# A change to a kernel

A Trainium2 kernel in raw Bass. Each change is traced through the code before it is run; then its result is given, and at the end why.

## The inputs

The reference program's inputs, by name, type and shape:

~~~text
L0_attn_hidden_states: float32 [4, 1024, 256]
L0_attn_in_proj_w: float32 [256, 1024]
L0_attn_conv_w: float32 [512, 4]
L0_attn_conv_b: float32 [512]
L0_attn_x_proj_w: float32 [512, 96]
L0_attn_dt_proj_w: float32 [64, 512]
L0_attn_dt_bias: float32 [512]
L0_attn_A_log: float32 [512, 16]
L0_attn_D_param: float32 [512]
L0_attn_out_proj_w: float32 [512, 256]
L0_ffn_gate_w: float32 [8, 256]
L0_ffn_gate_b: float32 [8]
L0_ffn_w1: float32 [8, 256, 512]
L0_ffn_b1: float32 [8, 512]
L0_ffn_w2: float32 [8, 512, 256]
L0_ffn_b2: float32 [8, 256]
L1_attn_Wqa: float32 [256, 64]
L1_attn_Wqb: float32 [64, 256]
L1_attn_Wkva: float32 [256, 32]
L1_attn_Wkvb: float32 [32, 128]
L1_attn_Wout: float32 [256, 256]
L1_attn_bout: float32 [256]
L1_ffn_gate_w: float32 [256, 8]
L1_ffn_w1: float32 [8, 256, 1024]
L1_ffn_w2: float32 [8, 1024, 256]
~~~

## The kernel

This version passes the check below. Parts that the changes do not touch are left out, as marked.

~~~python
from contextlib import ExitStack
import numpy as np
import concourse.bass as bass
from concourse import mybir
F32 = mybir.dt.float32
BF16 = mybir.dt.bfloat16
I32 = mybir.dt.int32
ALU = mybir.AluOpType
ACT = mybir.ActivationFunctionType
AX = mybir.AxisListType.X
P = 128
BANK = 512
BATCH, SEQ, DM = 4, 1024, 256
TOK = BATCH * SEQ
NT = TOK // P
TPB = SEQ // P
KC = DM // P
LN_EPS = 1e-5
DI, NST, NTAP, RANK = 512, 16, 4, 64
MT = DI // P
NBC = 2 * NST
XD = RANK + NBC
class Names:
    def __init__(self, nc, ctx, stage):
        self.nc, self.ctx, self.stage = nc, ctx, stage
    def sb(self, name, shape, dt=F32):
        return self.ctx.enter_context(self.nc.sbuf_tensor(f"{self.stage}_{name}", shape, dt))
    def sem(self, name):
        return self.nc.alloc_semaphore(name=f"{self.stage}_{name}")
# ... lines 30 to 42 left out
def layernorm_transpose(nc, stage, g, xnT, xn_all, load_from=None, rows_to=None, zero=(), ahead=()):
    with ExitStack() as ctx:
# ... lines 45 to 55 left out
        X, PS, ident = g["X"], g["PS"], g["ident"]
        block = ctx.enter_context(nc.Block())
        QT, HT = NT // 4, NT // 2
        CHAIN = 9
        @block.sync
        def _(sp):
            if not g["ident_loaded"]:
                g["ident_loaded"] = True
                sp.dma_start(ident[:, :], g["c_ident"]).then_inc(g["ident_in"], 16)
            if load_from is not None:
                rows = load_from.rearrange("b (t p) c -> p (b t) c", p=P)
                for i in range(4):
                    sp.dma_start(X[:, i * QT:(i + 1) * QT, :], rows[:, i * QT:(i + 1) * QT, :]).then_inc(x_in[i], 16)
# ... lines 69 to 92 left out
        def _(dve):
            def chain(half):
                at = slice(half * HT, (half + 1) * HT)
# ... lines 96 to 104 left out
                dve.tensor_scalar(var[:, at], var[:, at], 1.0 / DM, LN_EPS, ALU.mult, ALU.add).then_inc(small, 1)
# ... lines 106 to 113 left out
            for half in range(2):
                for i in (2 * half, 2 * half + 1):
                    if load_from is not None:
                        dve.wait_ge(x_in[i], 16)
                    four_at_a_time(dve, i * QT, (i + 1) * QT,
                                   lambda t: dve.bn_stats(stats[:, t, :], X[:, t, :]).then_inc(stats_done, 1))
                chain(half)
            dve.wait_ge(small, 2 * CHAIN)
            def normalise_odd(pair):
                t = 2 * pair + 1
                dve.tensor_scalar(xn_all[:, t, :], X[:, t, :], rstd[:, bass.ds(t, 1)], nmr[:, bass.ds(t, 1)],
# ... lines 125 to 131 left out
        def _(act):
            for half in range(2):
                at = slice(half * HT, (half + 1) * HT)
# ... lines 135 to 137 left out
                def normalise(i):
                    t = half * HT + (half + 1) * i
                    act.activation(xn_all[:, t, :], X[:, t, :], ACT.Identity, scale=rstd[:, bass.ds(t, 1)],
# ... lines 141 to 146 left out
        def _(pe):
            pe.wait_ge(g["ident_in"], 16)
            for pair in range(NT // 2):
# ... lines 150 to 156 left out
                for z in range(2):
                    for k in range(KC):
                        mm = pe.transpose(PS[:, pair % 4, (z * KC + k) * P:(z * KC + k + 1) * P],
                                          xn_all[:, 2 * pair + z, k * P:(k + 1) * P], ident[:, :])
                mm.then_inc(xnT_psum, 1)
CH = 512
NCH = TOK // CH
HB = SEQ // CH
def front_weights(n, g):
# ... lines 166 to 170 left out
    loads = Loads(n, "front", [(w_in[:, :, :], g["w_in"].rearrange("(k p) n -> p k n", p=P)),
                               (w_x[:, :, 0:NBC], g["w_x"][:, RANK:XD].rearrange("(m p) n -> p m n", p=P)),
                               (w_x[:, :, NBC:XD], g["w_x"][:, 0:RANK].rearrange("(m p) n -> p m n", p=P)),
                               (w_dt[NBC:XD, :], g["w_dt"]),
# ... lines 175 to 178 left out
def mamba_front(nc, g, xnT, bc_parts, dram, weights, ahead):
    with ExitStack() as ctx:
        n = Names(nc, ctx, "front")
        PS = g["PS"]
        w_in, w_x, w_dt, taps, cbias, loads = weights
        XS = 4
        xpad = n.sb("xpad", [P, MT, NTAP - 1 + SEQ])
        conv = n.sb("conv", [P, MT, CH])
        xc = n.sb("xc", [P, XS, MT, CH])
        zs = n.sb("zs", [P, 2, MT, CH])
        xd = n.sb("xd", [XD + 1, 2, CH])
        bc_rest = n.sb("bc_rest", [NBC, CH])
        bc_mid = n.sb("bc_mid", [NBC, CH], BF16)
# ... lines 192 to 224 left out
        def _(sp):
            ahead.start(sp)
            def chunk_of(name, c):
                h = c % HB
                return dram[name][c // HB, :, :, h * CH:(h + 1) * CH].rearrange("m p t -> p m t")
            for q in STEPS:
# ... lines 231 to 236 left out
                if mid(q):
                    c = q - 1
                    sp.wait_ge(xd_copied, c + 1)
                    sp.dma_start(dram["bc"][:, c * CH:(c + 1) * CH], xd[0:NBC, c % 2, :]).then_inc(out_bc[c % 2], 16)
                if head(q):
                    sp.wait_ge(silu_x, MT * (q + 1))
                    sp.dma_start(chunk_of("x", q), xc[:, q % XS, :, :]).then_inc(out_x[q % XS], 16)
                    sp.wait_ge(z_done, MT * (q + 1))
                    sp.dma_start(chunk_of("z", q), zs[:, q % 2, :, :]).then_inc(out_z[q % 2], 16)
# ... lines 246 to 253 left out
        def _(pe):
# ... lines 255 to 273 left out
            def x_proj(c):
                pe.wait_ge(silu_x, MT * (c + 1))
                bank_free("xd", c, 0)
                for m in range(MT):
                    mm = pe.matmul(PS[0:XD, bank_of("xd", c, 0), :], w_x[:, m, :], xc[:, c % XS, m, :],
# ... lines 279 to 302 left out
        def _(act):
# ... lines 304 to 312 left out
            def silu_conv(q, m):
# ... lines 314 to 317 left out
                act.activation(xc[:, q % XS, m, :], conv[:, m, :], ACT.Silu).then_inc(silu_x, 1)
            def silu_z(q, m):
# ... lines 320 to 322 left out
                act.activation(zs[:, q % 2, m, :], PS[:, bank_of("z", q, m), :], ACT.Silu).then_inc(z_done, 1)
# ... lines 324 to 369 left out
        def _(dve):
# ... lines 371 to 373 left out
            dve.memset(w_dt[0:NBC, :], 0.0).then_inc(made, 1)
# ... lines 375 to 409 left out
            def split_bc(c):
                at = slice(c * CH, (c + 1) * CH)
                bc = xd[0:NBC, c % 2, :]
                dve.wait_ge(xd_copied, c + 1)
                dve.tensor_copy(bc_parts[0:NBC, at], bc).then_inc(bc_dve, 1)
                dve.wait_ge(bc_dve, 5 * c + 1)
                dve.tensor_tensor(bc_rest[:, :], bc, bc_parts[0:NBC, at], ALU.subtract).then_inc(bc_dve, 1)
                dve.wait_ge(bc_dve, 5 * c + 2)
                dve.tensor_copy(bc_mid[:, :], bc_rest[:, :]).then_inc(bc_dve, 1)
                dve.tensor_copy(bc_parts[NBC:2 * NBC, at], bc_rest[:, :]).then_inc(bc_dve, 1)
                dve.wait_ge(bc_dve, 5 * c + 4)
                dve.tensor_tensor(bc_parts[2 * NBC:3 * NBC, at], bc_rest[:, :], bc_mid[:, :],
# ... lines 422 to 431 left out
        def _(pool):
            for c in range(NCH):
# ... lines 434 to 440 left out
                for m in range(MT):
                    pool.wait_ge(dt_done, MT * c + m + 1)
                    pool.tensor_tensor(du[:, m, :], lw[:, m, :], xc[:, c % XS, m, :], ALU.mult).then_inc(du_done, 1)
def scan_weights(n, g):
    rows_of = n.sb("rows_of", [3 * NBC, NBC])
    a_neg = n.sb("a_neg", [P, MT, NST])
    d_par = n.sb("d_par", [P, MT])
    w_out = n.sb("w_out", [P, MT, DM])
    loads = Loads(n, "scan", [(a_neg[:, :, :], g["a_log"].rearrange("(m p) s -> p m s", p=P)),
                              (d_par[:, :], g["d_par"].rearrange("(m p) -> p m", p=P)),
                              (w_out[:, :, :], g["w_out"].rearrange("(m p) c -> p m c", p=P)),
                              (rows_of[:, :], g["c_rows_of"])])
    return rows_of, a_neg, d_par, w_out, loads
def mamba_scan(nc, g, bc_parts, dram, weights):
    with ExitStack() as ctx:
        n = Names(nc, ctx, "scan")
        PS, X, ident = g["PS"], g["X"], g["ident"]
        rows_of, a_neg, d_par, w_out, loads = weights
        POOL_S, ACT_S = (3, 9, 15), (1, 4, 5, 7, 10, 11, 13)
        NP, NA = len(POOL_S), len(ACT_S)
        NV = NST - NP - NA
        NHC = 3
        BY_DVE = [s for s in range(NST) if s not in POOL_S and s not in ACT_S]
        pick = n.sb("pick", [3 * NBC, NV, P], BF16)
        dt, du = n.sb("dt", [P, 2, SEQ]), n.sb("du", [P, 2, SEQ])
        xc, zs = n.sb("xc", [P, SEQ]), n.sb("zs", [P, SEQ])
        c_all = n.sb("c_all", [P, NST, SEQ])
        b_all = n.sb("b_all", [P, NP, SEQ])
        dA, h = (n.sb(x, [P, 2, SEQ]) for x in ("dA", "h"))
        dBu = n.sb("dBu", [P, SEQ])
        hC = n.sb("hC", [P, NHC, SEQ])
        yz = n.sb("yz", [P, MT, SEQ])
        bc_rows = n.sb("bc_rows", [NBC, SEQ])
        bT = n.sb("bT", [P, TPB, NA])
        duT = n.sb("duT", [P, TPB, P])
        scaled = n.sb("scaled", [P, TPB, P])
        pick_made, a_step = n.sem("pick_made"), n.sem("a_step")
        dt_in = [n.sem(f"dt_in{i}") for i in range(2)]
        xz_in = n.sem("xz_in")
        b_psum = n.sem("b_psum")
        c_in = [n.sem(f"c_in{i}") for i in range(NST)]
        b_in = [n.sem(f"b_in{i}") for i in range(NP)]
        dA_done, scanned, hC_done, summed = (n.sem(x) for x in ("dA_done", "scanned", "hC_done", "summed"))
        dve_bu, pool_bu, act_bu = n.sem("dve_bu"), n.sem("pool_bu"), n.sem("act_bu")
        bc_in, bT_psum, bT_made = n.sem("bc_in"), n.sem("bT_psum"), n.sem("bT_made")
        duT_psum, duT_made, scaled_made = n.sem("duT_psum"), n.sem("duT_made"), n.sem("scaled_made")
        y_read, yz_done = n.sem("y_read"), n.sem("yz_done")
        out_psum, out_added = n.sem("out_psum"), n.sem("out_added")
        block = ctx.enter_context(nc.Block())
        YB, OB, TB = 4, 6, 7
        LAG = 3
        HALVES = SEQ // BANK
        FIN = LAG
        OUT0 = 5
        TURN = 13
        def groups(eng, group):
            for b in range(BATCH):
                for m in range(MT):
                    group(b, m, b == 0 and m == 0, b == BATCH - 1 and m == MT - 1, b > 0 and m < 2)
        def out_step(m, s, out):
            return next(((x // 2, x % 2) for x in range(2 * TPB) if out and m * NST + s == OUT0 + x * 3 // 2), None)
        def unit(b, m, s):
            return b * (MT * NST) + m * NST + s
        def by_pool(s):
            return POOL_S.index(s) if s in POOL_S else None
        def by_act(s):
            return ACT_S.index(s) if s in ACT_S else None
        def by_dve(s):
            return s not in POOL_S and s not in ACT_S
        def dve_units(b, m, s):
            return (b * MT + m) * NV + sum(by_dve(x) for x in range(s))
        def pair_of(s):
            return PS[:, (s % 2) * HALVES:(s % 2 + 1) * HALVES, :].rearrange("p a n -> p (a n)")
        @block.sync
        def _(sp):
            def rows(r, b):
                return dram["bc"][r:r + 1, bass.ds(b * SEQ, SEQ)].to_broadcast([P, SEQ])
            def load_c(b, s):
                sp.dma_start(c_all[:, s, :], rows(NST + s, b)).then_inc(c_in[s], 16)
            def load_b(b, i):
                sp.dma_start(b_all[:, i, :], rows(POOL_S[i], b)).then_inc(b_in[i], 16)
            def load_dt(b, m, early):
                G = b * MT + m
                if not early:
                    sp.wait_ge(dA_done, NST * (G - 1))
                    sp.wait_ge(dve_bu, NV * (G - 1))
                    sp.wait_ge(pool_bu, NP * (G - 1))
                    sp.wait_ge(duT_psum, HALVES * (G - 1))
                sp.dma_start(dt[:, m % 2, :], dram["dt"][b, m, :, :]).then_inc(dt_in[m % 2], 16)
                sp.dma_start(du[:, m % 2, :], dram["du"][b, m, :, :]).then_inc(dt_in[m % 2], 16)
            def group(b, m, first, last, out):
                if not last:
                    load_dt(*((b + 1, 0) if m == MT - 1 else (b, m + 1)), first)
                if not first:
                    sp.wait_ge(yz_done, b * MT + m)
                sp.dma_start(xc[:, :], dram["x"][b, m, :, :]).then_inc(xz_in, 16)
                sp.dma_start(zs[:, :], dram["z"][b, m, :, :]).then_inc(xz_in, 16)
                if m == 0 and b < BATCH - 1:
                    sp.wait_ge(bT_psum, b + 1)
                    sp.dma_start(bc_rows[:, :], dram["bc"][:, (b + 1) * SEQ:(b + 2) * SEQ]).then_inc(bc_in, 16)
                if m == MT - 1 and not last:
                    for s in range(NST):
                        sp.wait_ge(hC_done, unit(b, m, s) + 1)
                        load_c(b + 1, s)
                        if by_pool(s) is not None:
                            sp.wait_ge(pool_bu, NP * (b * MT + m) + by_pool(s) + 1)
                            load_b(b + 1, by_pool(s))
            load_dt(0, 0, True)
            sp.dma_start(bc_rows[:, :], dram["bc"][:, 0:SEQ]).then_inc(bc_in, 16)
            load_b(0, 0)
            for s in range(NST):
                load_c(0, s)
                if s in POOL_S[:-1]:
                    load_b(0, by_pool(s) + 1)
            for b in range(BATCH):
                for m in range(MT):
                    group(b, m, b == 0 and m == 0, b == BATCH - 1 and m == MT - 1, False)
        @block.tensor
        def _(pe):
            pe.wait_ge(pick_made, NV)
            def turn_b(b):
                pe.wait_ge(bc_in, 16 * (b + 1))
                for i in range(TPB):
                    mm = pe.transpose(PS[:, TB, i * NBC:(i + 1) * NBC], bc_rows[:, i * P:(i + 1) * P], ident[0:NBC, 0:NBC])
                mm.then_inc(bT_psum, 1)
            def turn_du(b, m, half):
                G = b * MT + m
                if half == 0:
                    pe.wait_ge(dt_in[m % 2], 32 * (2 * b + m // 2 + 1))
                if m == 0 and half == 0:
                    pe.wait_ge(bT_made, b + 1)
                else:
                    pe.wait_ge(duT_made, HALVES * G + half)
                for i in range(TPB // HALVES):
                    t = half * TPB // HALVES + i
                    mm = pe.transpose(PS[:, TB, i * P:(i + 1) * P], du[:, m % 2, t * P:(t + 1) * P], ident[:, :])
                mm.then_inc(duT_psum, 1)
            def turn_scaled(b, m, s, u):
                pe.wait_ge(scanned, u - 1)
                for half in range(HALVES):
                    pe.wait_ge(scaled_made, HALVES * (NA * (b * MT + m) + by_act(s)) + half + 1)
                    for i in range(TPB // HALVES):
                        mm = pe.transpose(PS[:, (s % 2) * HALVES + half, i * P:(i + 1) * P],
                                          scaled[:, half * TPB // HALVES + i, :], ident[:, :])
                    mm.then_inc(act_bu, 1)
            def broadcast_b(b, m, s, u, first_two):
# ... lines 587 to 591 left out
                if not first_two:
                    pe.wait_ge(scanned, u - 1)
                for i in range(HALVES):
                    mm = pe.matmul(PS[:, (s % 2) * HALVES + i, :], pick[:, BY_DVE.index(s), :],
                                   bc_parts[:, bass.ds(b * SEQ + i * BANK, BANK)], start=True, stop=True)
                mm.then_inc(b_psum, 1)
            def sum_states(b, m, s):
                u = unit(b, m, s)
                if s == 0 and not (isinstance(b, int) and b == 0 and m == 0):
                    pe.wait_ge(y_read, b * MT + m)
                pe.wait_ge(hC_done, u + 1)
                for i in range(HALVES):
                    mm = pe.matmul(PS[:, YB + i, :], ident[:, :], hC[:, u % NHC, i * BANK:(i + 1) * BANK],
                                   start=s == 0, stop=s == NST - 1, skip_group_check=True)
                mm.then_inc(summed, 1)
            def out_proj(b, i, half):
                k = b * TPB + i
                if half == 0:
                    if i == 0:
                        pe.wait_ge(yz_done, MT * (b + 1))
                    if i:
                        pe.wait_ge(out_added, k)
                for m in range(half * MT // 2, (half + 1) * MT // 2):
                    mm = pe.matmul(PS[:, OB, 0:DM], yz[:, m, i * P:(i + 1) * P], w_out[:, m, :],
                                   start=m == 0, stop=m == MT - 1, skip_group_check=True)
                if half:
                    mm.then_inc(out_psum, 1)
            def group(b, m, first, last, out):
                for s in range(NST):
                    if s < NST - 1:
                        broadcast_b(b, m, s + 1, unit(b, m, s + 1), first and s == 0)
                    elif not last:
                        nb, nm = (b + 1, 0) if m == MT - 1 else (b, m + 1)
                        broadcast_b(nb, nm, 0, unit(b, m, s) + 1, False)
                    if s == TURN and m == MT - 1 and not last:
                        turn_b(b + 1)
                    if s in (TURN, TURN + 1) and not last:
                        turn_du(*((b + 1, 0) if m == MT - 1 else (b, m + 1)), s - TURN)
                    if out_step(m, s, out):
                        out_proj(b - 1, *out_step(m, s, out))
                    if s >= LAG:
                        sum_states(b, m, s - LAG)
                    elif not first:
                        pb, pm = (b, m - 1) if m else (b - 1, MT - 1)
                        sum_states(pb, pm, s - LAG + NST)
            turn_b(0)
            for half in range(HALVES):
# ... lines 639 to 649 stand in the diff
            act.activation(a_neg[:, :, :], a_neg[:, :, :], ACT.Exp).then_inc(a_step, 1)
            act.wait_ge(a_step, 2)
            def take_b(b):
                act.wait_ge(bT_psum, b + 1)
                turned = PS[:, TB, 0:TPB * NBC].rearrange("p (i r) -> p i r", i=TPB)
                for i, s in enumerate(ACT_S):
                    op = act.activation(bT[:, :, i], turned[:, :, s], ACT.Copy)
                op.then_inc(bT_made, 1)
            def take_du(b, m, half):
                act.wait_ge(duT_psum, HALVES * (b * MT + m) + half + 1)
                at = slice(half * TPB // HALVES, (half + 1) * TPB // HALVES)
                act.activation(duT[:, at, :], PS[:, TB, :].rearrange("p (i d) -> p i d", i=TPB // HALVES),
                               ACT.Copy).then_inc(duT_made, 1)
            def scale(b, m, i, first):
                k = NA * (b * MT + m) + i
                if i == 0:
                    act.wait_ge(duT_made, HALVES * (b * MT + m + 1))
                for half in range(HALVES):
                    if not (first and i == 0):
                        act.wait_ge(act_bu, HALVES * (k - 1) + half + 1)
                    for t in range(half * TPB // HALVES, (half + 1) * TPB // HALVES):
                        op = act.activation(scaled[:, t, :], duT[:, t, :], ACT.Copy, scale=bT[:, t, i:i + 1])
                    op.then_inc(scaled_made, 1)
            def group(b, m, first, last, out):
                act.wait_ge(dt_in[m % 2], 32 * (2 * b + m // 2 + 1))
                nb, nm = (b + 1, 0) if m == MT - 1 else (b, m + 1)
                for s in range(NST):
                    u = unit(b, m, s)
                    if not (first and s < 2):
                        act.wait_ge(scanned, u - 1)
                    to = dA[:, s % 2, :] if by_pool(s) is None else pair_of(s)
                    act.activation(to, dt[:, m % 2, :], ACT.Exp, scale=a_neg[:, m, s:s + 1]).then_inc(dA_done, 1)
                    if s in ACT_S[:-1]:
                        scale(b, m, by_act(s) + 1, first)
                    if last:
                        continue
                    if s == TURN and nm == 0:
                        take_b(nb)
                    if s in (TURN, TURN + 1):
                        take_du(nb, nm, s - TURN)
                    if s == TURN + 1:
                        scale(nb, nm, 0, False)
            take_b(0)
            for half in range(HALVES):
                take_du(0, 0, half)
            scale(0, 0, 0, True)
            groups(act, group)
        @block.vector
        def _(dve):
            loads.wait(dve)
            for i, s in enumerate(BY_DVE):
                dve.tensor_copy(pick[:, i, :], rows_of[:, s:s + 1].to_broadcast([3 * NBC, P])).then_inc(pick_made, 1)
            dve.wait_ge(a_step, 1)
            dve.tensor_scalar(a_neg[:, :, :], a_neg[:, :, :], -1.0, None, ALU.mult).then_inc(a_step, 1)
            def times_b(b, m, s):
                if not by_dve(s):
                    return
                dve.wait_ge(b_psum, dve_units(b, m, s) + 1)
                if s == 0:
                    dve.wait_ge(dt_in[m % 2], 32 * (2 * b + m // 2 + 1))
                dve.tensor_tensor(pair_of(s), du[:, m % 2, :], pair_of(s), ALU.mult).then_inc(dve_bu, 1)
            def scan(b, m, s, first):
                u = unit(b, m, s)
                dve.wait_ge(dA_done, u + 1)
                if by_dve(s):
                    dve.wait_ge(dve_bu, dve_units(b, m, s) + 1)
                elif by_act(s) is not None:
                    dve.wait_ge(act_bu, HALVES * (NA * (b * MT + m) + by_act(s) + 1))
                else:
                    dve.wait_ge(pool_bu, NP * (b * MT + m) + by_pool(s) + 1)
                if not (first and s < 2):
                    dve.wait_ge(hC_done, u - 1)
                decay, drive = (dA[:, s % 2, :], pair_of(s)) if by_pool(s) is None else (pair_of(s), dBu[:, :])
                dve.tensor_tensor_scan(h[:, s % 2, :], decay, drive, 0.0, ALU.mult, ALU.add).then_inc(scanned, 1)
            def take_y(b, m):
                G = b * MT + m
                dve.wait_ge(summed, NST * (G + 1))
                dve.wait_ge(xz_in, 32 * (G + 1))
                dve.scalar_tensor_tensor(out=xc[:, :], in0=xc[:, :], scalar=d_par[:, m:m + 1],
                                         in1=PS[:, YB:YB + HALVES, :].rearrange("p a n -> p (a n)"),
                                         op0=ALU.mult, op1=ALU.add).then_inc(y_read, 1)
            def gate_y(b, m):
                G = b * MT + m
                if m == 0 and not (isinstance(b, int) and b == 0):
                    dve.wait_ge(out_added, TPB * b)
                dve.wait_ge(y_read, G + 1)
                dve.tensor_tensor(yz[:, m, :], xc[:, :], zs[:, :], ALU.mult).then_inc(yz_done, 1)
            def add_out(b, i):
                k = b * TPB + i
                dve.wait_ge(out_psum, k + 1)
                dve.tensor_tensor(X[:, k, :], X[:, k, :], PS[:, OB, 0:DM], ALU.add).then_inc(out_added, 1)
            def group(b, m, first, last, out):
                before = (b, m - 1) if m else (b - 1, MT - 1)
                for s in range(NST):
                    if s == FIN and not first:
                        take_y(*before)
                    scan(b, m, s, first)
                    step = out_step(m, s, out)
                    if step and step[1]:
                        add_out(b - 1, step[0])
                    if s == (NST - 3 if before[1] == 0 else FIN) and not first:
                        gate_y(*before)
                    if s < NST - 1:
                        times_b(b, m, s + 1)
                    elif not last:
# ... lines 755 to 764 stand in the diff
                if i == 0:
                    pool.wait_ge(dt_in[m % 2], 32 * (2 * b + m // 2 + 1))
                if m == 0:
                    pool.wait_ge(b_in[i], 16 * (b + 1))
                before = unit(b, m, s) - (s - POOL_S[i - 1] if i else s + NST - POOL_S[-1])
                if not (isinstance(b, int) and b == 0 and m == 0 and i == 0):
                    pool.wait_ge(scanned, before + 1)
                pool.tensor_tensor(dBu[:, :], du[:, m % 2, :], b_all[:, i, :], ALU.mult).then_inc(pool_bu, 1)
            def group(b, m, first, last, out):
                for s in range(NST):
                    u = unit(b, m, s)
                    for i, ps in enumerate(POOL_S):
                        if s == (POOL_S[i - 1] + 1 if i else 0):
                            drive(b, m, i, ps)
                    pool.wait_ge(scanned, u + 1)
                    if m == 0:
                        pool.wait_ge(c_in[s], 16 * (b + 1))
                    if not (first and s < NHC):
                        pool.wait_ge(summed, u - NHC + 1)
                    pool.tensor_tensor(hC[:, u % NHC, :], h[:, s % 2, :], c_all[:, s, :],
                                       ALU.mult).then_inc(hC_done, 1)
            groups(pool, group)
NE = 8
CG = 4
GW = P // CG
def gate_weights(n, gate, bias=None):
    w = n.sb("gate_w", [P, KC, GW])
    bias_sb = n.sb("gate_bias", [P, NE])
    pairs = [(w[:, :, :], gate.rearrange("(k p) e -> p k e", p=P))]
    if bias is not None:
        pairs.append((bias_sb[:, :], bias[None, :].to_broadcast([P, NE])))
    return w, bias_sb, Loads(n, "gate", pairs)
def expert_probs(nc, stage, g, xnT, weights, probs):
    with ExitStack() as ctx:
        n = Names(nc, ctx, stage)
        PS, ident = g["PS"], g["ident"]
        w, bias_sb, loads = weights
# ... lines 802 to 809 left out
        def _(pe):
            loads.wait(pe)
            for r in range(ROUNDS):
                for k in range(KC):
                    for j in range(CG):
                        mm = pe.matmul(PS[j * GW:(j + 1) * GW, r, :], w[:, k, :],
                                       xnT[:, k, (r * CG + j) * CH:(r * CG + j + 1) * CH],
                                       start=k == 0, stop=k == KC - 1, skip_group_check=True)
                mm.then_inc(lt_psum, 1)
            for r in range(ROUNDS):
                pe.wait_ge(lt_copied, r + 1)
                for i in range(TC):
                    mm = pe.transpose(PS[:, 2 + r, i * P:(i + 1) * P], lt[:, r * CH + i * P:r * CH + (i + 1) * P],
                                      ident[:, :])
# ... lines 824 to 860 left out
ROW = DM + NE
def top2_weights(n, g):
    HC = HID1 // P
    w1, w2 = n.sb("w1", [P, KC, NE * HID1]), n.sb("w2", [P, HC, NE * DM])
    b1, b2 = n.sb("b1", [P, NE * HID1]), n.sb("b2", [P, NE * DM])
# ... lines 866 to 882 left out
def route_top2(nc, g, probs, ids, owner, xn_rows, x_loads, consts, ahead):
    with ExitStack() as ctx:
        n = Names(nc, ctx, "route")
        PS = g["PS"]
# ... lines 887 to 916 left out
        def _(sp):
            sp.dma_start(xn_rows[0:TOK, DM:ROW].rearrange("(t p) e -> p t e", p=P), probs[:, :, :]).then_inc(gates_out, 16)
# ... lines 919 to 922 left out
        def _(dve):
# ... lines 924 to 971 left out
            for i in range(MARK_STEPS):
                at = slice(i * TM, (i + 1) * TM)
# ... lines 974 to 1007 left out
def experts_top2(nc, g, weights, ids, owner, xn_rows, x_rows):
    with ExitStack() as ctx:
        n = Names(nc, ctx, "ffn1")
        PS, ident = g["PS"], g["ident"]
# ... lines 1012 to 1018 left out
        sum_ = n.sb("sum", [P, 2, DM])
        y = n.sb("y", [P, NX, DM])
# ... lines 1021 to 1026 left out
        XT, HB_, HT, YB = 0, 2, 4, 6
# ... lines 1028 to 1044 left out
        def _(pe):
            loads.wait(pe)
            def turn_x(i, s):
# ... lines 1048 to 1050 left out
                for k in range(KC):
                    mm = pe.transpose(PS[:, XT + s % 2, k * P:(k + 1) * P], xg[:, s, k * P:(k + 1) * P], ident[:, :])
# ... lines 1053 to 1062 left out
            def turn_h(i, s):
# ... lines 1064 to 1066 left out
                for c in range(HC):
                    mm = pe.transpose(PS[:, HT + s % 2, c * P:(c + 1) * P], hid[:, s % 2, c * P:(c + 1) * P], ident[:, :])
                mm.then_inc(hT_psum, 1)
            def down(i, s):
# ... lines 1071 to 1074 left out
                for c in range(HC):
                    mm = pe.matmul(PS[:, YB + s % 2, 0:DM], hidT[:, s % 2, c, :], w2[:, c, bass.ds(e * DM, DM)],
# ... lines 1077 to 1115 left out
        def _(dve):
# ... lines 1117 to 1124 left out
            def body(i, s, first, ahead):
# ... lines 1126 to 1129 left out
                dve.tensor_tensor(sum_[:, s % 2, :], PS[:, YB + s % 2, 0:DM], b2[:, bass.ds(e * DM, DM)], ALU.add).then_inc(biased, 1)
# ... lines 1131 to 1133 left out
                dve.tensor_scalar(y[:, s, :], sum_[:, s % 2, :], xg[:, s, bass.ds(e + DM, 1)], None, ALU.mult).then_inc(y_ready, 1)
# ... lines 1135 to 1144 left out
NH, NKV, HD = 16, 4, 16
QL, KVL = 64, 32
LOW = QL + KVL
GH = NH // NKV
NQK = NH + NKV
# ... lines 1150 to 1152 left out
def project_weights(n, g):
    w_low = n.sb("w_low", [P, KC, LOW])
    w_up = n.sb("w_up", [LOW, NH * HD + NKV * HD * 2])
    cos = n.sb("cos", [P, TPB, HD])
    sin = n.sb("sin", [P, TPB, HD // 2])
    loads = Loads(n, "proj", [(w_low[:, :, 0:QL], g["wqa"].rearrange("(k p) n -> p k n", p=P)),
                              (w_low[:, :, QL:LOW], g["wkva"].rearrange("(k p) n -> p k n", p=P)),
                              (w_up[0:QL, 0:NH * HD], g["wqb"]), (w_up[QL:LOW, NH * HD:], g["wkvb"]),
                              (w_up[0:QL, NH * HD:], g["c_zeros"][0:QL, 0:NKV * HD * 2]),
                              (w_up[QL:LOW, 0:NH * HD], g["c_zeros"][QL:LOW, :]),
# ... lines 1163 to 1165 left out
def attn_project(nc, g, xnT, v_all, q_dram, k_dram, weights, ahead):
    with ExitStack() as ctx:
        n = Names(nc, ctx, "proj")
        PS, ident = g["PS"], g["ident"]
# ... lines 1170 to 1184 left out
        LB, UB, TB = 0, 1, 3
# ... lines 1186 to 1209 left out
        def _(pe):
            loads.wait(pe)
            def step(q, s, head, tail, first):
# ... lines 1213 to 1226 left out
                if tail:
# ... lines 1228 to 1230 left out
                    for blk in range(NB3):
                        rows = rows_of_block[blk]
                        for i in range(TC):
                            mm = pe.transpose(PS[0:rows, TB + blk, i * P:(i + 1) * P],
                                              rq[:, 1 - s, i, blk * 8:blk * 8 + rows // HD, :].rearrange("p h d -> p (h d)"),
                                              ident[:, :])
# ... lines 1237 to 1239 left out
        def _(act):
            act.wait_ge(v_set, 1)
            def step(q, s, head, tail, first):
# ... lines 1243 to 1247 left out
                if head:
# ... lines 1249 to 1251 left out
                    for i in range(TC):
                        act.wait_ge(up_psum, TC * q + i + 1)
                        bank = PS[:, UB + i % 2, :]
                        kv = bank[:, NH * HD:NH * HD + NKV * HD * 2].rearrange("p (h d z) -> p h d z", h=NKV, z=2)
                        act.activation(qk[:, s, i, 0:NH, :], bank[:, 0:NH * HD].rearrange("p (h d) -> p h d", h=NH),
                                       ACT.Copy, scale=HD ** -0.5).then_inc(up_copied, 1)
                        act.activation(qk[:, s, i, NH:NQK, :], kv[:, :, :, 0], ACT.Copy).then_inc(up_copied, 1)
                        act.activation(v_all[:, q * TC + i, :, 0:HD], kv[:, :, :, 1], ACT.Copy).then_inc(up_copied, 1)
                if tail:
                    for blk in range(NB3):
# ... lines 1262 to 1265 left out
                        act.activation(parts[0:rows, 1 - s, blk, 0, :], PS[0:rows, TB + blk, :], ACT.Copy).then_inc(part_act, 1)
# ... lines 1267 to 1272 left out
        def _(dve):
            loads.wait(dve)
            def step(q, s, head, tail, first):
                if tail:
                    for blk in range(NB3):
                        rows = rows_of_block[blk]
                        dve.wait_ge(part_act, 2 * NB3 * (q - 1) + blk + 1)
                        dve.tensor_tensor(rest[0:rows, blk, :], PS[0:rows, TB + blk, :], parts[0:rows, 1 - s, blk, 0, :],
# ... lines 1281 to 1322 left out
KB = SEQ // P
# ... lines 1324 to 1326 left out
PIECES = [
    [(0, 0, 0, 4, P), (1, 0, 0, 2, 2 * P), (1, 0, 2, 2, 2 * P)] + [(t, 0, j, 1, (t + 1) * P) for t in (2, 3) for j in range(GH)],
    [(4, 0, j, 1, BANK) for j in range(GH)] + [(4, 1, 0, 4, P)] +
    [(5, 0, j, 1, BANK) for j in range(GH)] + [(5, 1, 0, 2, 2 * P), (5, 1, 2, 2, 2 * P)] +
    [(t, part, j, 1, min((t + 1) * P - part * BANK, BANK)) for t in (6, 7) for part in range(2) for j in range(GH)],
# ... lines 1332 to 1352 left out
def schedule():
# ... lines 1354 to 1356 left out
    in_order = fill + [e for unit in units for step in unit for slot in step for e in slot] + ending
    return fill, units, ending, {e: k for k, e in enumerate(in_order)}
def attention_weights(n, g):
    mask_f = n.sb("mask_f", [P, P])
    bout = n.sb("bout", [P, DM])
    loads = Loads(n, "attn", [(mask_f[:, :], g["c_mask"]),
                              (bout[:, :], g["bout"][None, :].to_broadcast([P, DM]))])
    return mask_f, bout, loads
def attention(nc, g, v_all, o_all, w_out, q_dram, k_dram, m_dram, weights):
    with ExitStack() as ctx:
        n = Names(nc, ctx, "attn")
        PS, X, ident = g["PS"], g["X"], g["ident"]
# ... lines 1369 to 1372 left out
        Q = n.sb("Q", [KM, NKV, GH, SEQ], BF16)
        K = n.sb("K", [KM, NKV, SEQ], BF16)
        pt = n.sb("pt", [P, 4, GH, BANK])
        ot = n.sb("ot", [P, SEQ])
# ... lines 1377 to 1391 left out
        NSB, ST, OB = 3, 3, 7
# ... lines 1393 to 1398 left out
        def first_column(x):
            h, kb = STEPS[x]
            return max(0, kb * P - h * BANK)
        @block.sync
        def _(sp):
            def load(w):
                b, kv = divmod(w, NKV)
                for r in range(len(QPART)):
                    rows = slice(r * HD, (r + 1) * HD)
                    sp.dma_start(Q[rows, kv, :, :],
                                 q_dram[QPART[r], kv * GH * HD:(kv + 1) * GH * HD, b * SEQ:(b + 1) * SEQ]
                                 .rearrange("(h d) t -> d h t", d=HD)).then_inc(q_in[kv], 16)
                    sp.dma_start(K[rows, kv, :], k_dram[KPART[r], kv * HD:(kv + 1) * HD, b * SEQ:(b + 1) * SEQ]
                                 ).then_inc(q_in[kv], 16)
            def send_maxima(w, h):
# ... lines 1414 to 1417 left out
                sp.dma_start(Q[KR:KM, kv, :, h * BANK:(h + 1) * BANK],
# ... lines 1419 to 1422 left out
            sp.dma_start(w_out[:, :, :], g["wout"].rearrange("(k p) c -> p k c", p=P)).then_inc(w_loaded, 16)
# ... lines 1424 to 1433 left out
        def _(pool):
            loads.wait(pool)
            for w in range(NU):
# ... lines 1437 to 1443 left out
                for t in (2 * w, 2 * w + 1):
                    pool.tensor_tensor(X[:, t, :], X[:, t, :], bout[:, :], ALU.add).then_inc(x_biased, 1)
        @block.tensor
        def _(pe):
            loads.wait(pe)
            pe.wait_ge(consts, 3)
            def maxima_scores(w, h, i, k):
# ... lines 1451 to 1454 left out
                k0, diagonal = part * BANK, (tile + 1) * P - part * BANK <= BANK
                for z in range(nj):
                    at = z * width
                    mm = pe.matmul(PS[:, k % NSB, at:at + width], Q[0:KR, kv, j0 + z, tile * P:(tile + 1) * P],
                                   K[0:KR, kv, k0:k0 + width], start=True, stop=not diagonal, skip_group_check=True)
                    if diagonal:
                        mm = pe.matmul(PS[:, k % NSB, at + width - P:at + width], ident_b[:, :], mask[:, :],
                                       start=False, stop=True, skip_group_check=True)
                mm.then_inc(piece_made, 1)
            def turn_maxima(w, h, k):
# ... lines 1465 to 1468 left out
                pe.transpose(PS[0:GH * HK, k % NSB, 0:P], m_lo[:, w % 2, h, :, :].rearrange("p j i -> p (j i)"),
                             ident[:, :]).then_inc(piece_made, 1)
            def turn_out(w, h, k):
                pe.wait_ge(ot_copied, 2 * w + h + 1)
                for i in range(4):
                    at = h * BANK + i * P
                    mm = pe.transpose(PS[:, k % NSB, i * P:(i + 1) * P], ot[:, at:at + P], ident[:, :])
# ... lines 1476 to 1487 left out
            def scores_t(w, x, pair):
# ... lines 1489 to 1495 left out
                for z in range(2):
                    mm = pe.matmul(PS[:, ST + 2 * pair + z, 0:BANK - lo], K[:, kv, kb * P:(kb + 1) * P],
                                   Q[:, kv, 2 * pair + z, h * BANK + lo:(h + 1) * BANK],
                                   start=True, stop=True, skip_group_check=True)
# ... lines 1500 to 1529 left out
        def _(act):
            def copy_out(w, h):
# ... lines 1532 to 1534 left out
                act.activation(ot[:, h * BANK:(h + 1) * BANK], PS[:, OB, :], ACT.Copy).then_inc(ot_copied, 1)
# ... lines 1536 to 1551 left out
        def _(dve):
            dve.memset(K[KR:KM, :, :], 1.0).then_inc(consts, 1)
            dve.tensor_copy(ident_b[:, :], ident[:, :]).then_inc(consts, 1)
# ... lines 1555 to 1566 left out
            def cut(w, h, k):
                turn = 2 * w + h
                src = PS[0:GH * HK, k % NSB, 0:P]
                if turn:
                    dve.wait_ge(m_out, 16 * turn)
                dve.tensor_scalar(m_parts[:, 0, :], src, -1.0, None, ALU.mult).then_inc(m_step, 1)
                dve.wait_ge(m_step, 2 * turn + 1)
# ... lines 1574 to 1577 left out
                dve.wait_ge(m_step, 2 * turn + 2)
# ... lines 1579 to 1607 left out
def project_layernorm(nc, g, o_all, w_out, xnT, xn_all, rows_to, ahead):
    with ExitStack() as ctx:
        n = Names(nc, ctx, "oln")
        PS, X, ident = g["PS"], g["X"], g["ident"]
# ... lines 1612 to 1619 left out
        HT, QT, PAIRS = NT // 2, NT // 4, NT // 2
        OTB, OB = 4, 6
# ... lines 1622 to 1720 left out
        def _(dve):
            def add_o(t):
                dve.wait_ge(o_psum, t + 1)
                dve.tensor_tensor(X[:, t, :], X[:, t, :], PS[:, OB + t % 2, 0:DM], ALU.add).then_inc(o_added, 1)
            def count(t):
                dve.wait_ge(o_added, t + 1)
                dve.bn_stats(stats[:, t, :], X[:, t, :]).then_inc(stats_done, 1)
            def chain(half):
# ... lines 1729 to 1738 left out
                dve.tensor_scalar(var[:, at], var[:, at], 1.0 / DM, LN_EPS, ALU.mult, ALU.add).then_inc(small, 1)
# ... lines 1740 to 1797 left out
def choose_tokens(nc, g, probs, lane, vals, out_rows, consts):
    with ExitStack() as ctx:
        n = Names(nc, ctx, "choose")
        PS, X = g["PS"], g["X"]
# ... lines 1802 to 1819 left out
        def _(sp):
            sp.dma_start(out_rows.rearrange("(t p) c -> p t c", p=P), X[:, :, :]).then_inc(stored, 16)
# ... lines 1822 to 1910 left out
def experts_lists(nc, g, lane, vals, xn_rows, out_rows):
    with ExitStack() as ctx:
        n = Names(nc, ctx, "ffn2")
        PS, ident = g["PS"], g["ident"]
# ... lines 1915 to 1937 left out
        HB, YB, XB, LB = 0, 4, 6, 7
# ... lines 1939 to 1985 left out
        def _(pe):
# ... lines 1987 to 1995 left out
            def turn(e, pr, k, first):
# ... lines 1997 to 2086 left out
        def _(dve):
# ... lines 2088 to 2110 left out
            def body(e, s, first, last):
                for pr in range(PAIRS):
                    if pr == 1 and not last:
                        lists(e + 2, False)
                    for z in range(2):
# ... lines 2116 to 2119 left out
                        dve.tensor_tensor(y[:, pr, z * HALF:(z + 1) * HALF, :], PS[:, YB + z, :].rearrange("p (h c) -> p h c", h=HALF),
                                          gates[:, bass.ds(e, 1), b, :].rearrange("p e h -> p (e h)")[:, :, None]
                                          .to_broadcast([P, HALF, DM]), ALU.mult).then_inc(y_ready, 1)
# ... lines 2123 to 2173 left out
def mamba_layer(nc, g, load_from=None):
    dram = {k: scratch(nc, k, [BATCH, MT, P, SEQ]) for k in ("dt", "du", "x", "z")}
    dram["bc"] = scratch(nc, "bc", [NBC, TOK])
    with ExitStack() as whole:
        nm = Names(nc, whole, "mamba")
        bc_parts = nm.sb("bc_parts", [3 * NBC, TOK], BF16)
# ... lines 2180 to 2215 left out
def attention_layer(nc, g, o_all, w_out, load_from=None):
# ... lines 2217 to 2253 left out
    g["PS"] = ctx.enter_context(nc.psum_tensor("banks", [P, 8, BANK], F32))
    g["X"] = n.sb("X", [P, NT, DM])
    g["ident"] = n.sb("ident", [P, P])
# ... lines 2257 to 2259 left out
def program(nc, g, out):
    with ExitStack() as ctx:
# ... lines 2262 to 2267 left out
        w_out = Names(nc, ctx, "attn").sb("w_out", [P, KC, DM])
# ... lines 2269 to 2285 left out
~~~

## The check

Each version is built for the chip and then run in the instruction-level simulator with its race detector on. The run must end, and the outputs must be finite and agree with the reference within bounds. A version can fail by a data race, a semaphore race, a deadlock, NaN or inf, wrong values, a read of memory that it has not written, or a refusal by the build. The simulator fills memory that was never written with NaN and refuses most reads of bytes that still belong to an earlier tile.

## Change 1, to the kernel above

~~~diff
--- before.py
+++ after.py
@@ -639,11 +639,22 @@
                 turn_du(0, 0, half)
             broadcast_b(0, 0, 0, 0, True)
             groups(pe, group)
+            def last_proj(i, chunks):
+                for m in chunks:
+                    mm = pe.matmul(PS[:, i // 2, i % 2 * DM:(i % 2 + 1) * DM], yz[:, m, i * P:(i + 1) * P], w_out[:, m, :],
+                                   start=m == 0, stop=m == MT - 1, skip_group_check=True)
+                return mm
             for s in range(NST - LAG, NST):
                 sum_states(BATCH - 1, MT - 1, s)
+                if s >= NST - 2:
+                    pe.wait_ge(yz_done, MT * BATCH - 1)
+                    pe.wait_ge(scanned, unit(BATCH - 1, MT - 1, s) + 1)
+                    for i in range(TPB // 2):
+                        last_proj((s % 2) * TPB // 2 + i, range(MT - 1))
             for i in range(TPB):
-                for half in range(2):
-                    out_proj(BATCH - 1, i, half)
+                if i % (TPB // HALVES) == 0:
+                    pe.wait_ge(yz_done, MT * BATCH + i // (TPB // HALVES))
+                last_proj(i, range(MT - 1, MT)).then_inc(out_psum, 1)
         @block.scalar
         def _(act):
             loads.wait(act)
@@ -755,10 +766,19 @@
                         times_b(*((b + 1, 0) if m == MT - 1 else (b, m + 1)), 0)
             times_b(0, 0, 0)
             groups(dve, group)
-            take_y(BATCH - 1, MT - 1)
-            gate_y(BATCH - 1, MT - 1)
+            dve.wait_ge(summed, NST * MT * BATCH)
+            dve.wait_ge(xz_in, 32 * MT * BATCH)
+            for i in range(HALVES):
+                cols = slice(i * BANK, (i + 1) * BANK)
+                dve.scalar_tensor_tensor(out=xc[:, cols], in0=xc[:, cols], scalar=d_par[:, MT - 1:MT],
+                                         in1=PS[:, YB + i, :], op0=ALU.mult, op1=ALU.add).then_inc(y_read, 1)
+                dve.wait_ge(y_read, MT * BATCH + i)
+                dve.tensor_tensor(yz[:, MT - 1, cols], xc[:, cols], zs[:, cols], ALU.mult).then_inc(yz_done, 1)
             for i in range(TPB):
-                add_out(BATCH - 1, i)
+                k = (BATCH - 1) * TPB + i
+                dve.wait_ge(out_psum, k + 1)
+                dve.tensor_tensor(X[:, k, :], X[:, k, :], PS[:, i // 2, i % 2 * DM:(i % 2 + 1) * DM],
+                                  ALU.add).then_inc(out_added, 1)
         @block.gpsimd
         def _(pool):
             def drive(b, m, i, s):
~~~

### Trace

1. The hunks in order.
   - PE tail: defines `last_proj(i, chunks)`, writing `PS[:, i // 2, i % 2 * DM:(i % 2 + 1) * DM]` (banks 0 to 3, two tiles per bank). It runs chunks m = 0..2 early, after `sum_states` of s = 14 and 15, with waits on `yz_done` and `scanned`. The old `out_proj` loop becomes one m = 3 matmul per tile, with `yz_done` waits and `out_psum` increments.
   - DVE tail: `take_y`/`gate_y` of the last group become two 512-column halves on `xc`, `zs`, `d_par`, banks 4 and 5, `y_read` and `yz_done`. `add_out` becomes a loop reading banks 0 to 3 and incrementing `out_added`.

2. Constants: DI = 512, so MT = 4; TPB = 8; HALVES = 2; NST = 16; LAG = 3; BATCH = 4; DM = 256; BANK = 512. There are 256 units, numbered 0..255. The PE tail loop covers s = 13, 14, 15. At s = 14, `(s % 2) * TPB // 2` is 0, so tiles 0..3 go to banks 0 and 1. At s = 15 it is 4, so tiles 4..7 go to banks 2 and 3.

3. Are banks 0 and 1 free at s = 14? `pair_of(s)` gives banks 0,1 for even s and 2,3 for odd s. Unit 254 (s = 14) is a DVE state, and its scan reads `pair_of(14)` as the drive. PE waits `scanned` >= unit(3,3,14)+1 = 255, which that scan increments. No later unit uses the even pair. For s = 15, a pool state, ACT writes `pair_of(15)` and scan 255 reads it as the decay; PE waits `scanned` >= 256. Both pairs are released by these waits, so the suspected overwrite of a live drive or decay closes.

4. Are `yz[:, 0..2, :]` ready? `gate_y` has run for groups 0..14 once group (3,3) passes s = FIN = 3, because `before[1]` is 2 there. `yz_done` is then 15, and the wait is `MT * BATCH - 1` = 15. The three chunks are complete and no later instruction rewrites them.

5. Can the tail deadlock? PE at s = 15 runs `sum_states` first, taking `summed` to 256, and only then waits `scanned` >= 256. DVE issues scan 255 inside `groups`, before its tail wait `summed` >= 256. Pool produces `hC_done` 256 from that scan.
   - `y_read` is 15 before the tail. The halves make it 16 and 17, and the waits `MT * BATCH + i` are 16 and 17.
   - `yz_done` goes to 16 and 17. PE waits 16 at i = 0 and 17 at i = 4.
   - `out_psum` stands at 24 after three batches. DVE waits k + 1 = 25..32 for i = 0..7, met by eight increments.
   - `xz_in` reaches 32 * 16 = 512, as waited.

   Every wait has its producer, and in the order just traced no cycle appears.

6. Are the half-width operands legal and ordered? `in1=PS[:, YB + i, :]` is one PSUM input of 512 fp32; `xc[:, cols]` is SBUF. The Trainium skill's PSUM page allows a VectorE instruction one tensor input from PSUM, and this has one. The multiply that follows reads `xc` after the `y_read` wait, closing the same-engine read-after-write. `yz[:, 3, cols]` was last read by batch 2's projection. The wait `out_added` >= 24 in `gate_y` for (3,0) orders that read before the new write. Tiles 0..3 of `yz` columns are 0..511, the first half; tiles 4..7 are 512..1023. The two PE waits match those halves.

7. Accumulation at s = 14. Does the partial sum of a tile survive until its last chunk? Calls run `last_proj(0, range(3))`, then `last_proj(1, range(3))`, both in bank 0:
   - tile 0, m = 0, `start=m == 0` true: clears the bits of bank 0, writes columns 0..255, sets their bits;
   - tile 0, m = 1, 2: add;
   - tile 1, m = 0, start true: its target is columns 256..511 of the same bank 0, on the same 128 partitions.

   The Trainium skill's PSUM page states that the opening matmul of a group clears the written bits over the whole 2 KiB bank for every quadrant it writes, while leaving the data. So the bits of columns 0..255 are now clear, with tile 0's partial still in memory. Tile 1, m = 1, 2 then set bits only in columns 256..511.

8. Follow to the final loop. `last_proj(0, range(3, 4))` is m = 3 with start false, into columns 0..255. By the same page, a matmul without the opening flag overwrites where the bit is clear. Tile 0 becomes only the m = 3 product; the sum over m = 0..2 is lost. Tile 1's m = 3 finds its bits set, because nothing opened a group in bank 0 after tile 1 did, so it adds correctly. Could something set the bits of columns 0..255 in between? Between step 7 and the final loop, PE writes bank 1 (tiles 2, 3), then banks 4 and 5 through `sum_states`, then banks 2 and 3. None touches bank 0.

9. The other banks follow the same pattern. Tile 3's start clears tile 2 in bank 1, tile 5's clears tile 4 in bank 2, and tile 7's clears tile 6 in bank 3. Four of the eight token tiles of batch 3 (k = 24, 26, 28, 30) receive only one quarter of the inner dimension. `skip_group_check=True` is passed, so whatever group check that argument governs is not relied upon to stop this.

10. DVE against PE in one bank. After tile 0's m = 3 increments `out_psum` to 25, DVE may read bank 0 columns 0..255. PE may be writing tile 1, bank 0 columns 256..511, and nothing orders those two. The bytes are disjoint, but the skill's collision rule is per bank and quadrant. Timing softens it: PE starts tile 0 when `yz_done` is 16, while DVE must still do the second half's `scalar_tensor_tensor` and multiply, each 512 fp32 elements, before its first add. Tile 1 has probably finished by then. Tiles 4 and 5 start after `yz_done` 17, while DVE works through four adds first. A real overlap is possible, not certain.

11. Are the summed operands otherwise right? `X[:, k, :]` with k = 24 + i matches 256 columns of `i % 2`, and `w_out[:, m, :]` is [P, DM]. No shape or bound fault appears, and no unwritten byte is read: even tiles hold finite values.

12. Weighing. The lost partial sums of steps 7 to 9 occur on every schedule, since PE matmuls complete in program order, and yield finite wrong residuals in four tiles. The bank overlap of step 10 depends on timing or on how coarsely the detector compares PSUM accesses, so it ranks second. The forecast is a run that ends with wrong values in the even tiles of the last batch.

Verdict before the run: it gives wrong values (chance of passing: 4 in 100).

### Result

The version failed with a data race.

~~~text
PsumBankConflict: PSUM bank conflict (core 0): DVE READ(banks) and the earlier PE WRITE(banks) both use PSUM bank 0, partitions 0-31, and nothing orders them: the earlier instruction is PE instruction #2138 and engine DVE is only synchronized with PE instructions through #2137.
Prior Instruction I-5334 :  PE Matmult out=[dt.float32@banks_set+256:[[4096, 128], [1, 256]]] in=[dt.float32@mamba_w_out_set+768:[[1024, 128], [1, 256]], dt.float32@scan_yz_set+3200:[[4096, 128], [1, 128]]] start_tensor_calc=False stop_tensor_calc=True tile_size=(128, 128) tile_position=(0, 0)  update:S[scan_out_psum]++1
Current Instruction I-8479 : DVE TensorTensor wait:S[scan_out_psum]>=25 out=[dt.float32@all_X_set+6144:[[8192, 128], [1, 256]]] in=[dt.float32@all_X_set+6144:[[8192, 128], [1, 256]], dt.float32@banks_set:[[4096, 128], [1, 256]]] op=AluOpType.add  update:S[scan_out_added]++1
~~~

## Trying a fix

Step 10 names it: PE #2138 is tile 1's m = 3 matmul (`banks_set+256`, `scan_yz_set+3200`), whereas `out_psum` >= 25 covers only tile 0, through #2137. Each add needs its bank's second increment. Steps 7 to 9's lost sums need one `start` per bank.

~~~diff
--- before.py
+++ after.py
@@ -643,5 +643,5 @@
                 for m in chunks:
                     mm = pe.matmul(PS[:, i // 2, i % 2 * DM:(i % 2 + 1) * DM], yz[:, m, i * P:(i + 1) * P], w_out[:, m, :],
-                                   start=m == 0, stop=m == MT - 1, skip_group_check=True)
+                                   start=m == 0 and i % 2 == 0, stop=m == MT - 1, skip_group_check=True)
                 return mm
             for s in range(NST - LAG, NST):
@@ -777,5 +777,5 @@
             for i in range(TPB):
                 k = (BATCH - 1) * TPB + i
-                dve.wait_ge(out_psum, k + 1)
+                dve.wait_ge(out_psum, k + 2 - i % 2)
                 dve.tensor_tensor(X[:, k, :], X[:, k, :], PS[:, i // 2, i % 2 * DM:(i % 2 + 1) * DM],
                                   ALU.add).then_inc(out_added, 1)
~~~

The waits become 26, 26, 28, 28, 30, 30, 32, 32, all within PE's eight increments, so each bank is complete before DVE reads it. The even tile's start clears the whole bank; the odd tile's first matmul then finds clear bits and overwrites, and both keep their sums. The remaining risk is that the simulator treats a first matmul without start in columns 256..511 differently, or that a fault later in the tail now shows. Chance of passing: 90 in 100.

The patched version passed the check.

The pass confirms the order and the sums together. Neither hunk was tested alone, and the patched version was not run on a chip. The patch cures both faults: the even wait asks for the bank's second increment, and one `start` per bank keeps the earlier partial sums. It gives up only the overlap of DVE's even-tile add with PE's odd-tile matmul; the two-tile banks and early chunks stay.

## Why change 1 failed

The Trainium skill's PSUM page decides both faults: two engines on one bank and quadrant need an order, whatever the columns, and an opening matmul clears the written bits of the whole bank for every quadrant it writes. Before the change, `out_proj` kept one tile at a time in bank `OB`, and `pe.wait_ge(out_added, k)` held the next tile until DVE had added the last.

By that page, an actual overlap on a chip raises an error and mostly corrupts the read. Here DVE must first finish the second half's two instructions, and PE the twelve early matmuls of tiles 4 to 7 after the last `summed`. Which side is later is not settled, so an overlap is possible (not run). The lost partial sums would harm a chip by the same page's zero-region rule.

The trace in hindsight. Step 10 found the pair and wrote "nothing orders those two", then let timing decide: "A real overlap is possible, not certain". Its timing argument was also incomplete. "PE starts tile 0 when `yz_done` is 16" leaves out the twelve matmuls of tiles 4 to 7 that PE runs between its last `summed` and tile 0's m = 3, so "Tile 1 has probably finished by then" was not shown.

Step 12 left open how coarsely the detector compares PSUM accesses, and ranked this fault second. The check includes a race detector, and the printed waits already showed that the edge is missing on every schedule.

Step 12 ranked the wrong values first because they occur on every schedule, but so does the missing order, and the bank conflict stopped the run at the tail's first add, before outputs could be compared. The lost sums of steps 7 to 9 stand by the skill's rule, yet no run showed them: the patched version mended both faults in one try.

To carry over. When a change packs two PE output tiles into one PSUM bank and another engine reads them one by one, check that each read is ordered against every write to the same bank and quadrant: either the read waits for that write, or the write waits for the read. Judge the missing order by the waits, not by likely timing. Check also that no start flag clears the bits of another group in that bank and quadrant that still has matmuls to add.
